# A change to a kernel

A Trainium2 kernel in Tile for eight cores. Each change is traced through the code before it is run; then its result is given, and at the end why.

## The inputs

From the reference program:

~~~python
kernel_name = 'mk_prb_d1_jaxref_r4_bb15a5'
~~~

The reference program's inputs, by name, type and shape, before any split over the cores:

~~~text
L0_attn_x: bfloat16 [2, 2048, 256]
L0_attn_w_down_q: bfloat16 [128, 256]
L0_attn_w_down_kv: bfloat16 [128, 256]
L0_attn_w_up_q: bfloat16 [1024, 128]
L0_attn_w_up_k: bfloat16 [1024, 128]
L0_attn_w_up_v: bfloat16 [1024, 128]
L0_attn_w_out: bfloat16 [256, 1024]
L0_attn_ln_scale: bfloat16 [256]
L0_attn_ln_bias: bfloat16 [256]
L0_ffn_router_w: bfloat16 [256, 16]
L0_ffn_w_gate_up: bfloat16 [16, 256, 512]
L0_ffn_w_down: bfloat16 [16, 256, 256]
~~~

## The kernel

This version passes the check below.

~~~python
import numpy as np
import concourse.bass as bass
from concourse import mybir
F32 = mybir.dt.float32
F16 = mybir.dt.float16
BF16 = mybir.dt.bfloat16
AF = mybir.ActivationFunctionType
ALU = mybir.AluOpType
AX = mybir.AxisListType
EPS = 1e-5
U32 = mybir.dt.uint32
I32 = mybir.dt.int32
def input_shard_spec():
    return {
        "L0_attn_x": ("core_a", ("core_b", "hbm"), None),
        "L0_attn_w_up_q": (("core_b", "hbm"), None),
        "L0_attn_w_up_k": (("core_b", "hbm"), None),
        "L0_attn_w_up_v": (("core_b", "hbm"), None),
    }
def _rope_tables():
    inv = (1.0 / 10000.0 ** (np.arange(0, 64, 2, dtype=np.float32) / 64)).astype(np.float32)
    t = np.arange(2048, dtype=np.float32)
    fr = np.outer(t, inv)
    cos = np.concatenate([np.cos(fr), np.cos(fr)], -1)[:, ::2]
    sin = np.concatenate([np.sin(fr), np.sin(fr)], -1)[:, ::2]
    idx = (np.arange(128) % 64) // 2
    return cos[:, idx].T.astype(np.float16), sin[:, idx].T.astype(np.float16)
def kernel(tc, ins, outs):
    nc = tc.nc
    x, out = ins["L0_attn_x"], outs[0]
    cos_np, sin_np = _rope_tables()
    cos_d = nc.inline_tensor(np.ascontiguousarray(cos_np), name="rope_cos")
    sin_d = nc.inline_tensor(np.ascontiguousarray(sin_np), name="rope_sin")
    id_d = nc.inline_tensor(np.eye(128, dtype=np.float16), name="ident16")
    tri = np.triu(np.ones((16, 16))).T.reshape(-1)
    rc_np = np.concatenate(
        [np.arange(16), 64 * np.arange(8), tri, np.arange(128), np.repeat(np.arange(32), 16)]
    ).astype(np.float16)
    rc_d = nc.inline_tensor(np.tile(rc_np, (128, 1)), name="route_const")
    up_d = nc.inline_tensor(np.triu(np.ones((128, 128)), 1).astype(np.float16), name="upper16")
    tok_d = nc.inline_tensor(
        (np.arange(128)[:, None] + 128 * np.arange(4)[None, :]).astype(np.float32), name="tok_ids"
    )
    xnd = nc.dram_tensor("xn_scratch", [512, 256], F16)
    ys = nc.dram_tensor("ys_scratch", [2048, 256], F16)
    pid_pe = nc.tensor.partition_id()
    a_pe = nc.tensor.snap((pid_pe // 4) * 4)
    from contextlib import ExitStack
    with ExitStack() as es:
        cp = es.enter_context(tc.sbuf_pool(name="const", bufs=1))
        wp = es.enter_context(tc.sbuf_pool(name="work", bufs=2))
        pb = es.enter_context(tc.sbuf_pool(name="pt", bufs=8))
        ps = es.enter_context(tc.psum_pool(name="ps", bufs=1))
        def psB(shape=(128, 512), dt=F32):
            return ps.tile(list(shape), dt, name="psR", tag="R", bufs=6)
        def psO(i):
            return ps.tile([128, 2, 2, 65], F32, name=f"psO{i}", tag=f"O{i}", bufs=1)
        def warm(n):
            t = psB()
            for _ in range(n):
                nc.tensor.matmul(t[:], wrm[:, 0:128], wrm[:], start=True, stop=True)
        ms = ExitStack()
        ms.enter_context(tc.manual_schedule(engines=None))
        wrm = cp.tile([128, 512], F16, name="wrm")
        nc.vector.memset(wrm[:], 0.0)
        dm = cp.tile([128, 2], F32, name="dm")
        nc.gpsimd.memset(dm[:], 1.0)
        nc.scalar.activation(dm[:, 0:1], dm[:, 1:2], AF.Sqrt)
        xo = cp.tile([128, 4, 256], BF16, name="xo")
        xov = x[0].rearrange("(g p) d -> p g d", p=128)
        for b in range(2):
            nc.sync.dma_start(out=xo[:, 2 * b : 2 * b + 2, :], in_=xov[:, 2 * b : 2 * b + 2, :])
        id16 = cp.tile([128, 128], F16, name="id16")
        nc.sync.dma_start(out=id16[:], in_=id_d[:, :])
        lnr = cp.tile([4, 128], BF16, name="lnr")
        nc.sync.dma_start(out=lnr[0:2, :], in_=ins["L0_attn_ln_scale"][:].rearrange("(h p) -> h p", p=128))
        nc.sync.dma_start(out=lnr[2:4, :], in_=ins["L0_attn_ln_bias"][:].rearrange("(h p) -> h p", p=128))
        wdn = cp.tile([128, 2, 256], BF16, name="wdn")
        nc.sync.dma_start(out=wdn[:, 1, :], in_=ins["L0_attn_w_down_kv"][:, :])
        nc.sync.dma_start(out=wdn[:, 0, :], in_=ins["L0_attn_w_down_q"][:, :])
        wup = cp.tile([128, 3, 2, 128], BF16, name="wup")
        for i, n in ((1, "k"), (0, "q"), (2, "v")):
            nc.sync.dma_start(
                out=wup[:, i, :, :], in_=ins[f"L0_attn_w_up_{n}"][:, :].rearrange("(a p) c -> p a c", p=128)
            )
        rw = cp.tile([128, 2, 16], BF16, name="rw")
        nc.scalar.dma_start(out=rw[:], in_=ins["L0_ffn_router_w"][:, :].rearrange("(k p) e -> p k e", p=128))
        rc = cp.tile([128, 920], F16, name="rc")
        nc.scalar.dma_start(out=rc[:], in_=rc_d[:, :])
        upper = cp.tile([128, 128], F16, name="upper")
        nc.scalar.dma_start(out=upper[:], in_=up_d[:, :])
        tok = cp.tile([128, 4], F32, name="tok")
        nc.scalar.dma_start(out=tok[:], in_=tok_d[:, :])
        cosT = cp.tile([128, 2048], F16, name="cosT")
        sinT = cp.tile([128, 2048], F16, name="sinT")
        nc.sync.dma_start(out=cosT[:], in_=cos_d[:, :])
        nc.sync.dma_start(out=sinT[:], in_=sin_d[:, :])
        wout = wp.tile([128, 2, 1024], BF16, name="wout", tag="wgu", bufs=4)
        nc.sync.dma_start(out=wout[:], in_=ins["L0_attn_w_out"][:, :].rearrange("(k p) e -> p k e", p=128))
        ones = cp.tile([128, 128], F16, name="ones")
        nc.gpsimd.memset(ones[:], 1.0)
        one = cp.tile([128, 128], F16, name="one")
        nc.gpsimd.memset(one[:], 0.0)
        nc.gpsimd.memset(one[0:1, :], 1.0)
        nc.gpsimd.memset(one[64:65, :], 1.0)
        NBQ = 4
        bq = [cp.tile([128, 256], F16, name=f"bq{i}") for i in range(NBQ)]
        for i in range(NBQ):
            nc.gpsimd.memset(bq[i][:], 0.0)
        va = cp.tile([128, 16, 4, 65], F16, name="va")
        nc.gpsimd.memset(va[:, :, :, 64:65], 1.0)
        warm(9)
        ckv = [cp.tile([128, 512], F16, name=f"c{i}") for i in range(2)]
        cR = [cp.tile([128, 8, 512], F16, name=f"cR{i}") for i in range(2)]
        ots = [cp.tile([128, 8, 2, 128], F16, name=f"ot{g}") for g in range(4)]
        recvs = [cp.tile([128, 8, 256], F16, name=f"recv{g}") for g in range(4)]
        fins = [cp.tile([128, 256], BF16, name=f"fin{g}") for g in range(4)]
        evs = [cp.tile([128, 8, 256], BF16, name=f"every{g}") for g in range(4)]
        cc = es.enter_context(
            tc.collective(replica_groups=[list(range(8))], shared_outs=[t[:] for t in cR + recvs + evs], sems=10)
        )
        st = cp.tile([128, 4, 6], F32, name="st")
        mv = cp.tile([128, 4, 2], F32, name="mv")
        idb = cp.tile([128, 128], BF16, name="idb")
        for t in range(4):
            nc.vector.bn_stats(st[:, t, :], xo[:, t, :])
            if t == 1:
                nc.vector.tensor_copy(idb[:], id16[:])
        for t in range(4):
            nc.vector.bn_aggr(mv[:, t, :], st[:, t, :])
        rs = cp.tile([128, 2, 4], F32, name="rs")
        nc.vector.tensor_scalar(rs[:, 0, :], mv[:, :, 1], 1.0 + EPS, EPS * EPS, op0=ALU.mult, op1=ALU.add)
        nc.vector.tensor_scalar(rs[:, 1, :], mv[:, :, 1], EPS, None, op0=ALU.add)
        nc.scalar.activation(rs[:], rs[:], AF.Sqrt)
        plr = psB([128, 4], BF16)
        nc.tensor.transpose(plr[:], lnr[:], idb[0:4, 0:4])
        lnf = cp.tile([128, 4], F32, name="lnf")
        nc.vector.tensor_copy(lnf[:], plr[:])
        lnb = cp.tile([128, 2], BF16, name="lnb")
        nc.vector.tensor_copy(lnb[:], plr[:, 2:4])
        nc.vector.reciprocal(rs[:], rs[:])
        wds = cp.tile([128, 2, 2, 128], F16, name="wds")
        wdu = cp.tile([128, 2, 2, 128], BF16, name="wdu")
        cbias = cp.tile([128, 2], F32, name="cbias")
        for i in (1, 0):
            pw = psB([128, 2, 128], BF16)
            for h in range(2):
                nc.tensor.transpose(pw[:, h, :], wdn[:, i, h * 128 : h * 128 + 128], idb[:])
            nc.scalar.copy(wdu[:, i], pw[:])
        xh = cp.tile([128, 4, 256], F16, name="xh")
        base = cp.tile([128, 4, 256], F32, name="base")
        xn16 = cp.tile([128, 4, 256], F16, name="xn16")
        for t in range(4):
            nc.vector.tensor_scalar(
                xh[:, t, :], xo[:, t, :], mv[:, t, 0:1], rs[:, 0, t : t + 1], op0=ALU.subtract, op1=ALU.mult
            )
        pcs = {}
        for i in (1, 0):
            pcs[i] = psB([128, 1], F32)
            for h in range(2):
                nc.tensor.matmul(pcs[i][:], wdu[:, i, h, :], lnb[:, h : h + 1], start=h == 0, stop=h == 1)
        warm(2)
        xhT = [cp.tile([128, 512], F16, name=f"xhT{h}") for h in range(2)]
        for h in range(2):
            nc.vector.tensor_scalar(wds[:, 1, h, :], wdu[:, 1, h, :], lnf[:, h : h + 1], None, op0=ALU.mult)
        for h in range(2):
            pt = psB([128, 512], F16)
            for t in range(4):
                nc.tensor.transpose(pt[:, t * 128 : t * 128 + 128], xh[:, t, h * 128 : h * 128 + 128], id16[:])
            if h == 0:
                nc.scalar.copy(xhT[0][:], pt[:])
            else:
                nc.vector.tensor_copy(xhT[1][:], pt[:])
        for i in (1, 0):
            nc.vector.tensor_copy(cbias[:, i : i + 1], pcs[i][:])
        for h in range(2):
            nc.vector.tensor_scalar(wds[:, 0, h, :], wdu[:, 0, h, :], lnf[:, h : h + 1], None, op0=ALU.mult)
        for i in (1, 0):
            pc = psB()
            for h in range(2):
                nc.tensor.matmul(pc[:], wds[:, i, h, :], xhT[h][:], start=h == 0, stop=h == 1)
            nc.scalar.activation(ckv[i][:], pc[:], AF.Identity, bias=cbias[:, i : i + 1])
            cc.remote_dma_broadcast_einops(cR[i][:], ckv[i][:], remote_sem=cc.sems[8 + i], repeat="R p f -> S p R f")
            cc.wait_inc(cc.sems[8 + i], 16, acquire=[cR[i][:]])
        for t in range(4):
            nc.vector.tensor_scalar(
                xn16[:, t, :], xo[:, t, :], mv[:, t, 0:1], rs[:, 1, t : t + 1], op0=ALU.subtract, op1=ALU.mult
            )
        nc.sync.dma_start(out=xnd[:, :].rearrange("(g p) d -> p g d", p=128), in_=xn16[:])
        def base_init(t):
            nc.gpsimd.tensor_scalar(
                base[:, t, :], xo[:, t, :], mv[:, t, 0:1], rs[:, 1, t : t + 1], op0=ALU.subtract, op1=ALU.mult
            )
            nc.gpsimd.tensor_tensor(base[:, t, :], base[:, t, :], xo[:, t, :], op=ALU.add)
        wuT = cp.tile([128, 2, 2, 256], F16, name="wuT")
        wvT = cp.tile([128, 256], F16, name="wvT")
        for i in (1, 0, 2):
            pw = psB([128, 2, 128], BF16)
            for h in range(2):
                nc.tensor.transpose(pw[:, h, :], wup[:, i, h, :], idb[:])
            pwf = pw[:].rearrange("p a b -> p (a b)")
            if i == 2:
                nc.scalar.copy(wvT[:], pwf)
            else:
                sc = 0.125 if i == 0 else 1.0
                nc.scalar.activation(wuT[:, i, 0, :], pwf, AF.Copy, scale=sc)
                src = wuT[:, i, 0, :].rearrange("p (i two) -> p i two", two=2)
                dst = wuT[:, i, 1, :].rearrange("p (i two) -> p i two", two=2)
                nc.vector.tensor_scalar(dst[:, :, 0:1], src[:, :, 1:2], -1.0, None, op0=ALU.mult)
                nc.vector.tensor_copy(dst[:, :, 1:2], src[:, :, 0:1])
        qT = [cp.tile([128, 4, 4, 128], F16, name=f"qT{j}") for j in range(2)]
        kT = [cp.tile([128, 2048], F16, name=f"kT{j}") for j in range(2)]
        woT = cp.tile([128, 8, 256], BF16, name="woT")
        def rope(i, j, n, mode):
            pr = []
            for r in range(2):
                p_ = psB((128, 4, 128))
                if i == 1:
                    rhs = cR[1][:, bass.ds(a_pe + n, 1), :].rearrange("p o f -> p (o f)")
                else:
                    rhs = cR[0][:, bass.ds(a_pe, 4), n * 128 : n * 128 + 128]
                nc.tensor.matmul(p_[:], wuT[:, i, r, j * 128 : j * 128 + 128], rhs, start=True, stop=True)
                pr.append(p_)
            if i == 1:
                dst = kT[j][:, n * 512 : n * 512 + 512].rearrange("p (c f) -> p c f", c=4)
                tabs = [t[:, n * 512 : n * 512 + 512].rearrange("p (c f) -> p c f", c=4) for t in (cosT, sinT)]
            else:
                dst = qT[j][:, n]
                tabs = [
                    t[:].rearrange("p (c g f) -> p g c f", c=4, g=4)[:, n] for t in (cosT, sinT)
                ]
            tt = [wp.tile([128, 4, 128], F16, name=f"t{r}") for r in range(2)]
            ev = [wp.tile([128, 4, 128], F16, name=f"ev{r}") for r in range(2)]
            for r in range(2):
                nc.scalar.copy(ev[r][:], pr[r][:])
            nc.vector.tensor_tensor(tt[0][:], ev[0][:], tabs[0], op=ALU.mult)
            (nc.vector if mode < 2 else nc.gpsimd).tensor_tensor(tt[1][:], ev[1][:], tabs[1], op=ALU.mult)
            (nc.vector if mode == 0 else nc.gpsimd).tensor_tensor(dst, tt[0][:], tt[1][:], op=ALU.add)
        def vproj(t2):
            pv = psB()
            for u in range(2):
                t = t2 * 2 + u
                nc.tensor.matmul(
                    pv[:, u * 256 : u * 256 + 256],
                    cR[1][:, bass.ds(a_pe + t // 4, 1), (t % 4) * 128 : (t % 4) * 128 + 128].rearrange(
                        "p o f -> p (o f)"
                    ),
                    wvT[:],
                    start=True,
                    stop=True,
                )
            nc.scalar.copy(va[:, 2 * t2 : 2 * t2 + 2, :, 0:64], pv[:].rearrange("p (u h d) -> p u h d", u=2, h=4))
        def wo_t(t2):
            pw = psB([128, 2, 2, 128], BF16)
            for t in range(2):
                for h in range(2):
                    tt = 2 * t2 + t
                    nc.tensor.transpose(pw[:, t, h, :], wout[:, h, tt * 128 : tt * 128 + 128], idb[:])
            nc.scalar.copy(woT[:, 2 * t2 : 2 * t2 + 2, :], pw[:].rearrange("p t a b -> p t (a b)"))
        xnT = [cp.tile([128, 512], F16, name=f"xnT{h}") for h in range(2)]
        for h in range(2):
            pt = psB([128, 512], F16)
            for g in range(4):
                nc.tensor.transpose(pt[:, g * 128 : g * 128 + 128], xn16[:, g, h * 128 : h * 128 + 128], id16[:])
            if h == 0:
                nc.scalar.copy(xnT[0][:], pt[:])
            else:
                nc.vector.tensor_copy(xnT[1][:], pt[:])
        warm(3)
        lps = psB((128, 4, 16))
        for g in range(4):
            for h in range(2):
                nc.tensor.matmul(
                    lps[:, g, :], xnT[h][:, g * 128 : g * 128 + 128], rw[:, h, :], start=h == 0, stop=h == 1
                )
        lg = cp.tile([128, 4, 16], F32, name="lg")
        nc.vector.tensor_copy(lg[:], lps[:])
        m8 = cp.tile([128, 4, 8], F32, name="m8")
        i8 = cp.tile([128, 4, 8], U32, name="i8")
        for g in range(4):
            nc.vector.max(m8[:, g, :], lg[:, g, :])
        for g in range(4):
            nc.vector.max_index(i8[:, g, :], m8[:, g, :], lg[:, g, :])
        ix = cp.tile([128, 4, 2], F32, name="ix")
        nc.vector.tensor_copy(ix[:], i8[:, :, 0:2])
        mk = [cp.tile([128, 4, 16], F16, name=f"mk{k}") for k in range(2)]
        for k in range(2):
            nc.vector.tensor_tensor(
                mk[k][:],
                rc[:, 0:16].unsqueeze(1).to_broadcast([128, 4, 16]),
                ix[:, :, k].unsqueeze(2).to_broadcast([128, 4, 16]),
                op=ALU.is_equal,
            )
        mm = cp.tile([128, 4, 16], F16, name="mm")
        nc.vector.tensor_tensor(mm[:], mk[0][:], mk[1][:], op=ALU.add)
        warm(4)
        rope(1, 0, 0, 0)
        rope(0, 0, 0, 0)
        pps = psB((128, 5, 16))
        for g in (4, 0, 1, 2, 3):
            for g2 in range(min(g + 1, 4)):
                nc.tensor.matmul(
                    pps[:, g, :],
                    (upper if g2 == g else ones)[:],
                    mm[:, g2, :],
                    start=g2 == 0,
                    stop=g2 == min(g, 3),
                )
        tb = cp.tile([128, 16, 8], F32, name="tb")
        nc.vector.tensor_tensor(
            tb[:],
            rc[:, 16:24].unsqueeze(1).to_broadcast([128, 16, 8]),
            pps[:, 4, :].unsqueeze(2).to_broadcast([128, 16, 8]),
            op=ALU.is_lt,
        )
        nb = cp.tile([128, 16], F32, name="nb")
        nc.vector.tensor_reduce(nb[:], tb[:], axis=AX.X, op=ALU.add)
        t3 = cp.tile([128, 16, 16], F32, name="t3")
        nc.vector.tensor_tensor(
            t3[:],
            nb[:].unsqueeze(1).to_broadcast([128, 16, 16]),
            rc[:, 24:280].rearrange("p (a b) -> p a b", a=16),
            op=ALU.mult,
        )
        ce = cp.tile([128, 16], F32, name="ce")
        nc.vector.tensor_reduce(ce[:], t3[:], axis=AX.X, op=ALU.add)
        s64 = cp.tile([128, 16], F32, name="s64")
        nc.vector.tensor_tensor(s64[:], ce[:], nb[:], op=ALU.subtract)
        nc.vector.tensor_scalar(s64[:], s64[:], 64.0, None, op0=ALU.mult)
        sl_ = cp.tile([128, 4, 16], F32, name="sl_")
        nc.vector.tensor_tensor(
            sl_[:], pps[:, 0:4, :], s64[:].unsqueeze(1).to_broadcast([128, 4, 16]), op=ALU.add
        )
        rope(1, 0, 1, 1)
        idx = cp.tile([128, 2, 4], I32, name="idx")
        tp = cp.tile([128, 2, 4, 16], F32, name="tp")
        sf = cp.tile([128, 2, 4], F32, name="sf")
        for k in range(2):
            nc.vector.tensor_tensor(tp[:, k], sl_[:], mk[k][:], op=ALU.mult)
        nc.vector.tensor_reduce(sf[:], tp[:], axis=AX.X, op=ALU.add)
        nc.vector.tensor_scalar(idx[:], sf[:], 2047.0, None, op0=ALU.min)
        lohi = cp.tile([128, 2, 2, 4], I32, name="lohi")
        nc.vector.tensor_scalar(lohi[:, 0], idx[:], 127, None, op0=ALU.bitwise_and)
        nc.vector.tensor_scalar(lohi[:, 1], idx[:], 7, None, op0=ALU.logical_shift_right)
        lof = cp.tile([128, 2, 8], F16, name="lof")
        nc.vector.tensor_copy(lof[:], lohi[:].rearrange("p a k g -> p a (k g)"))
        rope(1, 0, 2, 1)
        LO = cp.tile([128, 8, 128], F16, name="LO")
        nc.vector.tensor_tensor(
            LO[:],
            rc[:, 280:408].unsqueeze(1).to_broadcast([128, 8, 128]),
            lof[:, 0, :].unsqueeze(2).to_broadcast([128, 8, 128]),
            op=ALU.is_equal,
        )
        HI = cp.tile([128, 8, 16], F16, name="HI")
        nc.vector.tensor_tensor(
            HI[:],
            rc[:, 0:16].unsqueeze(1).to_broadcast([128, 8, 16]),
            lof[:, 1, :].unsqueeze(2).to_broadcast([128, 8, 16]),
            op=ALU.is_equal,
        )
        HT = cp.tile([128, 2, 4, 16], F16, name="HT")
        nc.vector.tensor_tensor(
            HT[:],
            HI[:].rearrange("p (k g) e -> p k g e", k=2),
            tok[:].unsqueeze(1).unsqueeze(3).to_broadcast([128, 2, 4, 16]),
            op=ALU.mult,
        )
        inv = cp.tile([128, 16], I32, name="inv")
        blk = cp.tile([1, 32], I32, name="blk")
        def route_tail():
            pin = psB((128, 16))
            for i in range(8):
                nc.tensor.matmul(
                    pin[:], LO[:, i, :], HT[:].rearrange("p k g e -> p (k g) e")[:, i, :], start=i == 0, stop=i == 7
                )
            nc.vector.tensor_copy(inv[:], pin[:])
            bt = cp.tile([1, 32, 16], F32, name="bt")
            nc.vector.tensor_tensor(
                bt[:],
                ce[0:1, :].unsqueeze(1).to_broadcast([1, 32, 16]),
                rc[0:1, 408:920].rearrange("p (a b) -> p a b", a=32),
                op=ALU.is_le,
            )
            bf = cp.tile([1, 32], F32, name="bf")
            nc.vector.tensor_reduce(bf[:], bt[:], axis=AX.X, op=ALU.add)
            nc.vector.tensor_scalar(blk[:], bf[:], 15.0, None, op0=ALU.min)
        wk = cp.tile([128, 2, 4], F32, name="wk")
        def route_w():
            e2 = cp.tile([128, 4], F32, name="e2")
            nc.vector.tensor_tensor(e2[:], m8[:, :, 1], m8[:, :, 0], op=ALU.subtract)
            nc.scalar.activation(e2[:], e2[:], AF.Exp)
            sm_ = cp.tile([128, 4], F32, name="sm_")
            nc.vector.tensor_scalar(sm_[:], e2[:], 2.0, 2.0, op0=ALU.mult, op1=ALU.add)
            nc.vector.reciprocal(wk[:, 0, :], sm_[:])
            nc.vector.tensor_tensor(wk[:, 1, :], wk[:, 0, :], e2[:], op=ALU.mult)
        ygs = {}
        xsl = {}
        def ffn_g(P):
            xsl[P] = wp.tile([128, 256], F16, name="xsl", bufs=4)
            nc.gpsimd.indirect_dma_start(
                out=xsl[P][:],
                out_offset=None,
                in_=xnd[:, :],
                in_offset=bass.IndirectOffsetOnAxis(ap=inv[:, P : P + 1], axis=0),
            )
        xsT = {}
        gts = {}
        wds_ = {}
        def ffn_t(P):
            pt = psB((128, 2, 128), F16)
            for h in range(2):
                nc.tensor.transpose(pt[:, h, :], xsl[P][:, h * 128 : h * 128 + 128], id16[:])
            xsT[P] = wp.tile([128, 2, 128], F16, name="xsT", bufs=2)
            nc.scalar.copy(xsT[P][:], pt[:])
        def ffn_w(P):
            wgu = wp.tile([128, 2, 2, 512], BF16, name="wgu", tag="wgu", bufs=4)
            wdw = wp.tile([128, 2, 2, 256], BF16, name="wdw", tag="wdw", bufs=4)
            for i in range(2):
                b = 2 * P + i
                e = nc.values_load(
                    blk[0:1, b : b + 1],
                    engines=[mybir.EngineType.SP],
                    min_val=0,
                    max_val=15,
                    skip_runtime_bounds_check_because="a count of 16 flags, clamped to 15",
                )
                nc.sync.dma_start(
                    out=wgu[:, i],
                    in_=ins["L0_ffn_w_gate_up"][bass.ds(e, 1)].rearrange("o (k p) f -> p (o k) f", p=128),
                )
                nc.sync.dma_start(
                    out=wdw[:, i], in_=ins["L0_ffn_w_down"][bass.ds(e, 1)].rearrange("o (k p) f -> p (o k) f", p=128)
                )
            wds_[P] = (wgu, wdw)
        def ffn_gu(P):
            wgu = wds_[P][0]
            pg = psB((128, 4, 128))
            for i in range(2):
                for fb in range(4):
                    for h in range(2):
                        nc.tensor.matmul(
                            pg[:, fb, i * 64 : i * 64 + 64],
                            wgu[:, i, h, fb * 128 : fb * 128 + 128],
                            xsT[P][:, h, i * 64 : i * 64 + 64],
                            start=h == 0,
                            stop=h == 1,
                        )
            th = wp.tile([128, 2, 128], F32, name="th")
            nc.scalar.activation(th[:], pg[:, 0:2, :], AF.Tanh, scale=0.5)
            gu = wp.tile([128, 4, 128], F32, name="gu")
            nc.scalar.copy(gu[:], pg[:])
            v = wp.tile([128, 2, 128], F32, name="v")
            nc.gpsimd.tensor_tensor(v[:], gu[:, 0:2, :], gu[:, 2:4, :], op=ALU.mult)
            nc.gpsimd.tensor_tensor(th[:], th[:], v[:], op=ALU.mult)
            gts[P] = wp.tile([128, 2, 128], F16, name="gt", bufs=3)
            nc.gpsimd.tensor_tensor(gts[P][:], th[:], v[:], op=ALU.add)
        def ffn_d(P):
            py = psB((128, 256))
            for f in range(2):
                for i in range(2):
                    nc.tensor.matmul(
                        py[i * 64 : i * 64 + 64, :],
                        gts[P][:, f, i * 64 : i * 64 + 64],
                        wds_[P][1][:, i, f, :],
                        start=f == 0,
                        stop=f == 1,
                    )
            ysb = wp.tile([128, 256], F16, name="ysb", bufs=3)
            nc.scalar.copy(ysb[:], py[:])
            nc.sync.dma_start(out=ys[P * 128 : P * 128 + 128, :], in_=ysb[:])
        def ffn_step(i):
            if i < 16:
                ffn_t(i)
            if 0 <= i - 1 < 16:
                ffn_gu(i - 1)
            if 0 <= i - 2 < 16:
                ffn_d(i - 2)
        def ffn_comb(g):
            if not ygs:
                ygs[0] = wp.tile([128, 2, 4, 256], F16, name="yg", tag="wgu", bufs=4)
            yg = ygs[0]
            for k in range(2):
                nc.gpsimd.indirect_dma_start(
                    out=yg[:, k, g, :],
                    out_offset=None,
                    in_=ys[:, :],
                    in_offset=bass.IndirectOffsetOnAxis(ap=idx[:, k, g : g + 1], axis=0),
                )
            for k in range(2):
                yw = wp.tile([128, 256], F32, name="yw")
                nc.gpsimd.tensor_scalar(yw[:], yg[:, k, g, :], wk[:, k, g : g + 1], None, op0=ALU.mult)
                nc.gpsimd.tensor_tensor(base[:, g, :], base[:, g, :], yw[:], op=ALU.add)
        units = [(g, j, u) for g in range(4) for j in range(2) for u in range(2)]
        mps = {}
        def a_step(w, i):
            g, j, u = units[w]
            qt, n = i // 4, i % 4
            if i == 0:
                mps[w] = wp.tile([128, 2, 2, 4], F32, name="mp")
            pas = [psB(), psB()]
            for h in range(2):
                nc.tensor.matmul(
                    pas[h][:],
                    qT[j][h * 64 : h * 64 + 64, g, 2 * u + qt, :],
                    kT[j][h * 64 : h * 64 + 64, n * 512 : n * 512 + 512],
                    start=True,
                    stop=True,
                )
            for h in range(2):
                nc.vector.tensor_reduce(mps[w][:, h, qt, n : n + 1], pas[h][:], axis=AX.X, op=ALU.max)
            if i == 7:
                nm = wp.tile([128, 2, 2], F16, name="nm16")
                nc.vector.tensor_reduce(nm[:], mps[w][:], axis=AX.X, op=ALU.max, negate=True)
                for h in range(2):
                    nc.sync.dma_start(
                        out=bq[w % NBQ][h * 64 : h * 64 + 1, :].rearrange("o (p t) -> o p t", t=2), in_=nm[:, h, :]
                    )
        pts = {}
        def s_step(w, k, alt):
            g, j, u = units[w]
            alloc = psB
            pbs = [alloc((128, 2, 256)), alloc((128, 2, 256))]
            for kk in range(2):
                kt = 2 * k + kk
                for h in range(2):
                    nc.tensor.matmul(
                        pbs[h][:, kk, :],
                        kT[j][h * 64 : h * 64 + 64, kt * 128 : kt * 128 + 128],
                        qT[j][h * 64 : h * 64 + 64, g, 2 * u : 2 * u + 2, :],
                        start=kk == 0,
                        stop=False,
                        skip_group_check=True,
                    )
            for h in range(2):
                nc.tensor.matmul(
                    pbs[h][:].rearrange("p k (t f) -> p k t f", t=2),
                    one[h * 64 : h * 64 + 64, :],
                    bq[w % NBQ][h * 64 : h * 64 + 64, :]
                    .rearrange("k (p t) -> k t p", t=2)
                    .unsqueeze(1)
                    .to_broadcast([64, 2, 2, 128]),
                    start=False,
                    stop=True,
                    skip_group_check=True,
                )
            pts[w, k] = []
            for h in range(2):
                pT = pb.tile([128, 2, 256], F16, name="pT")
                nc.scalar.activation(pT[:], pbs[h][:], AF.Exp)
                pts[w, k].append(pT)
        pos = {}
        ons = {}
        NU = len(units)
        def av_step(w, k):
            g, j, u = units[w]
            if k == 0:
                pos[w] = [psO(0), psO(1)]
            po = pos[w]
            for h in range(2):
                for kk in range(2):
                    kt = 2 * k + kk
                    for qt in range(2):
                        for r in range(2):
                            nc.tensor.matmul(
                                po[r][:, h, qt, :],
                                pts[w, k][h][r * 64 : r * 64 + 64, kk, qt * 128 : qt * 128 + 128],
                                va[r * 64 : r * 64 + 64, kt, 2 * j + h, :],
                                start=kt == 0 and qt == 0 and h == 0,
                                stop=kt == 15,
                                skip_group_check=True,
                            )
            if k == 7:
                lo = wp.tile([128, 2, 2, 65], F32, name="lo")
                nc.scalar.copy(lo[:], po[0][:])
                sm = wp.tile([128, 2, 2, 65], F32, name="sm")
                nc.vector.tensor_tensor(sm[:], lo[:], po[1][:], op=ALU.add)
                rz = wp.tile([128, 2, 2], F32, name="rz")
                nc.vector.reciprocal(rz[:], sm[:, :, :, 64])
                on = wp.tile([128, 2, 2, 64], F16, name="on")
                (nc.vector if w == NU - 1 else nc.gpsimd).tensor_tensor(
                    on[:].rearrange("p t h d -> p h t d"),
                    sm[:, :, :, 0:64],
                    rz[:].unsqueeze(3).to_broadcast([128, 2, 2, 64]),
                    op=ALU.mult,
                )
                ons[w] = on
        def ot_step(w):
            g, j, u = units[w]
            pt_ = psB((128, 2, 128), F16)
            for qt in range(2):
                nc.tensor.transpose(pt_[:, qt, :], ons[w][:, qt, :, :].rearrange("p h d -> p (h d)"), id16[:])
            dst = [ots[g][:, 4 * rep + 2 * u : 4 * rep + 2 * u + 2, j, :] for rep in range(2)]
            nc.vector.tensor_copy(dst[0], pt_[:])
            if w == NU - 1:
                nc.scalar.copy(dst[1], pt_[:])
            else:
                nc.gpsimd.tensor_copy(dst[1], dst[0])
        out_view = out.rearrange("a (c g p) d -> g p (a c) d", g=4, p=128)
        def exchange(g):
            cc.remote_dma_broadcast_einops(
                recvs[g][:],
                ots[g][:].rearrange("p s a b -> p s (a b)"),
                remote_sem=cc.sems[2 * g],
                rearrange="R p S f -> S p R f",
            )
            cc.wait_inc(cc.sems[2 * g], 16, acquire=[recvs[g][:]])
        def finish(g):
            pf = psB((128, 256), F32)
            for r in range(4):
                for j in range(2):
                    nc.tensor.matmul(
                        pf[:],
                        recvs[g][:, bass.ds(a_pe + r, 1), j * 128 : j * 128 + 128].rearrange("p o f -> p (o f)"),
                        woT[:, r * 2 + j, :],
                        start=r == 0 and j == 0,
                        stop=r == 3 and j == 1,
                    )
            nc.vector.tensor_tensor(fins[g][:], pf[:], base[:, g, :], op=ALU.add)
            cc.remote_dma_broadcast_einops(
                evs[g][:], fins[g][:], remote_sem=cc.sems[2 * g + 1], repeat="R p f -> S p R f"
            )
            cc.wait_inc(cc.sems[2 * g + 1], 16, acquire=[evs[g][:]])
        def store(g):
            for hf in range(2):
                (nc.scalar if hf and g == 3 else nc.sync).dma_start(
                    out=out_view[g][:, 4 * hf : 4 * hf + 4, :], in_=evs[g][:, 4 * hf : 4 * hf + 4, :]
                )
        NS = 8 * NU
        LEAD, LAG = 11, 2
        filler = {}
        def at(t, f, *args):
            filler.setdefault(t, []).append(lambda: f(*args))
        at(0, rope, 1, 0, 3, 1)
        at(1, route_tail)
        at(12, route_w)
        for n in range(4):
            at(2 * n + 3, rope, 1, 1, n, 1)
        at(11, rope, 0, 1, 0, 1)
        for t2 in range(8):
            at(t2 + 2, vproj, t2)
        TF = [5, 8, 11, 14] + [20 + 6 * i for i in range(14)]
        for P in range(16):
            at(max(TF[P] - 5, 3), ffn_g, P)
            at(3 if P < 3 else TF[P - 2] + 1, ffn_w, P)
        for i in range(18):
            at(TF[i], ffn_step, i)
        for g in range(4):
            at(20 + 5 * g, base_init, g)
            at(TF[17] + 3 + 4 * g, ffn_comb, g)
            at(TF[13 + g], wo_t, g)
        for g in range(1, 4):
            for j in range(2):
                at(TF[4 * g + 2 * j - 1], rope, 0, j, g, 2)
        FIN = {(14, 3): 0, (14, 7): 1, (15, 3): 2}
        STO = {(14, 7): 0, (15, 3): 1, (15, 7): 2}
        ms.close()
        with tc.manual_schedule(engines={mybir.EngineType.PE, mybir.EngineType.Pool}):
            for t in range(NS + LEAD + LAG):
                s = t - LEAD
                if t < NS:
                    a_step(t // 8, t % 8)
                for f in filler.get(t, ()):
                    f()
                if 0 <= s < NS:
                    s_step(s // 8, s % 8, t >= NS + 1)
                if s >= LAG:
                    w, k = divmod(s - LAG, 8)
                    if k == 1:
                        av_step(w, 0)
                    if k != 0:
                        av_step(w, k)
                    if k == 3 and w > 0:
                        ot_step(w - 1)
                        if w % 4 == 0:
                            exchange(w // 4 - 1)
                    if (w, k) in FIN:
                        finish(FIN[w, k])
                    if (w, k) in STO:
                        store(STO[w, k])
            ot_step(NU - 1)
            exchange(3)
            finish(3)
            store(3)
~~~

## The check

Each version is built for the chip and then run in the instruction-level simulator with its race detector on. The run must end, and the outputs must be finite and agree with the reference within bounds. A version can fail by a data race, a semaphore race, a deadlock, NaN or inf, wrong values, a read of memory that it has not written, or a refusal by the build. The simulator fills memory that was never written with NaN and refuses most reads of bytes that still belong to an earlier tile. Tile gives a tile its slot at its first write; tiles of one tag take their slots in the order in which the code first writes them, while other ready work may be reordered; a deadlock over slots is found when the kernel is built.

## Change 1, to the kernel above

~~~diff
--- before.py
+++ after.py
@@ -49,12 +49,31 @@
     with ExitStack() as es:
         cp = es.enter_context(tc.sbuf_pool(name="const", bufs=1))
         wp = es.enter_context(tc.sbuf_pool(name="work", bufs=2))
-        pb = es.enter_context(tc.sbuf_pool(name="pt", bufs=8))
+        pb = es.enter_context(tc.sbuf_pool(name="pt", bufs=4))
         ps = es.enter_context(tc.psum_pool(name="ps", bufs=1))
+        def psD():
+            return ps.tile([128, 2, 512], F32, name="psD", tag="D", bufs=3)
+        half_state = []
         def psB(shape=(128, 512), dt=F32):
-            return ps.tile(list(shape), dt, name="psR", tag="R", bufs=6)
-        def psO(i):
-            return ps.tile([128, 2, 2, 65], F32, name=f"psO{i}", tag=f"O{i}", bufs=1)
+            if not half_state:
+                t = psD()
+                half_state.append(t[:, 1])
+                ap = t[:, 0]
+            else:
+                ap = half_state.pop()
+            if dt != F32:
+                ap = ap.bitcast(dt)
+            n = 1
+            for d in shape[1:]:
+                n *= d
+            ap = ap[:, 0:n]
+            if len(shape) == 3:
+                ap = ap.rearrange("p (a b) -> p a b", a=shape[1])
+            elif len(shape) == 4:
+                ap = ap.rearrange("p (a b c) -> p a b c", a=shape[1], b=shape[2])
+            return ap
+        oo = ps.tile([128, 2, 512], F32, name="psOO")
+        po = [oo[:, r, 0:260].rearrange("p (h t d) -> p h t d", h=2, t=2) for r in range(2)]
         def warm(n):
             t = psB()
             for _ in range(n):
@@ -110,14 +129,17 @@
         va = cp.tile([128, 16, 4, 65], F16, name="va")
         nc.gpsimd.memset(va[:, :, :, 64:65], 1.0)
         warm(9)
-        ckv = [cp.tile([128, 512], F16, name=f"c{i}") for i in range(2)]
-        cR = [cp.tile([128, 8, 512], F16, name=f"cR{i}") for i in range(2)]
+        qg = [cp.tile([128, 128], F16, name="cq0"), cp.tile([128, 3, 128], F16, name="cq1")]
+        ckv = cp.tile([128, 512], F16, name="ckv")
+        cRk = cp.tile([128, 8, 512], F16, name="cRk")
+        cRq0 = cp.tile([128, 8, 128], F16, name="cRq0")
+        cRq1 = cp.tile([128, 8, 3, 128], F16, name="cRq1")
         ots = [cp.tile([128, 8, 2, 128], F16, name=f"ot{g}") for g in range(4)]
         recvs = [cp.tile([128, 8, 256], F16, name=f"recv{g}") for g in range(4)]
         fins = [cp.tile([128, 256], BF16, name=f"fin{g}") for g in range(4)]
         evs = [cp.tile([128, 8, 256], BF16, name=f"every{g}") for g in range(4)]
         cc = es.enter_context(
-            tc.collective(replica_groups=[list(range(8))], shared_outs=[t[:] for t in cR + recvs + evs], sems=10)
+            tc.collective(replica_groups=[list(range(8))], shared_outs=[t[:] for t in [cRk, cRq0, cRq1] + recvs + evs], sems=11)
         )
         st = cp.tile([128, 4, 6], F32, name="st")
         mv = cp.tile([128, 4, 2], F32, name="mv")
@@ -175,13 +197,28 @@
             nc.vector.tensor_copy(cbias[:, i : i + 1], pcs[i][:])
         for h in range(2):
             nc.vector.tensor_scalar(wds[:, 0, h, :], wdu[:, 0, h, :], lnf[:, h : h + 1], None, op0=ALU.mult)
-        for i in (1, 0):
-            pc = psB()
-            for h in range(2):
-                nc.tensor.matmul(pc[:], wds[:, i, h, :], xhT[h][:], start=h == 0, stop=h == 1)
-            nc.scalar.activation(ckv[i][:], pc[:], AF.Identity, bias=cbias[:, i : i + 1])
-            cc.remote_dma_broadcast_einops(cR[i][:], ckv[i][:], remote_sem=cc.sems[8 + i], repeat="R p f -> S p R f")
-            cc.wait_inc(cc.sems[8 + i], 16, acquire=[cR[i][:]])
+        pc = psB()
+        for h in range(2):
+            nc.tensor.matmul(pc[:], wds[:, 1, h, :], xhT[h][:], start=h == 0, stop=h == 1)
+        nc.scalar.activation(ckv[:], pc[:], AF.Identity, bias=cbias[:, 1:2])
+        cc.remote_dma_broadcast_einops(cRk[:], ckv[:], remote_sem=cc.sems[8], repeat="R p f -> S p R f")
+        cc.wait_inc(cc.sems[8], 16, acquire=[cRk[:]])
+        pc = psB()
+        for h in range(2):
+            nc.tensor.matmul(pc[:], wds[:, 0, h, :], xhT[h][:], start=h == 0, stop=h == 1)
+        nc.scalar.activation(qg[0][:], pc[:, 0:128], AF.Identity, bias=cbias[:, 0:1])
+        cc.remote_dma_broadcast_einops(cRq0[:], qg[0][:], remote_sem=cc.sems[9], repeat="R p f -> S p R f")
+        cc.wait_inc(cc.sems[9], 16, acquire=[cRq0[:]])
+        nc.scalar.activation(
+            qg[1][:], pc[:, 128:512].rearrange("p (g f) -> p g f", g=3), AF.Identity, bias=cbias[:, 0:1]
+        )
+        cc.remote_dma_broadcast_einops(
+            cRq1[:].rearrange("p r g f -> p r (g f)"),
+            qg[1][:].rearrange("p g f -> p (g f)"),
+            remote_sem=cc.sems[10],
+            repeat="R p f -> S p R f",
+        )
+        cc.wait_inc(cc.sems[10], 16, acquire=[cRq1[:]])
         for t in range(4):
             nc.vector.tensor_scalar(
                 xn16[:, t, :], xo[:, t, :], mv[:, t, 0:1], rs[:, 1, t : t + 1], op0=ALU.subtract, op1=ALU.mult
@@ -212,13 +249,14 @@
         kT = [cp.tile([128, 2048], F16, name=f"kT{j}") for j in range(2)]
         woT = cp.tile([128, 8, 256], BF16, name="woT")
         def rope(i, j, n, mode):
+            half_state.clear()
             pr = []
             for r in range(2):
                 p_ = psB((128, 4, 128))
                 if i == 1:
-                    rhs = cR[1][:, bass.ds(a_pe + n, 1), :].rearrange("p o f -> p (o f)")
+                    rhs = cRk[:, bass.ds(a_pe + n, 1), :].rearrange("p o f -> p (o f)")
                 else:
-                    rhs = cR[0][:, bass.ds(a_pe, 4), n * 128 : n * 128 + 128]
+                    rhs = cRq1[:, bass.ds(a_pe, 4), n - 1, :] if n else cRq0[:, bass.ds(a_pe, 4), :]
                 nc.tensor.matmul(p_[:], wuT[:, i, r, j * 128 : j * 128 + 128], rhs, start=True, stop=True)
                 pr.append(p_)
             if i == 1:
@@ -242,7 +280,7 @@
                 t = t2 * 2 + u
                 nc.tensor.matmul(
                     pv[:, u * 256 : u * 256 + 256],
-                    cR[1][:, bass.ds(a_pe + t // 4, 1), (t % 4) * 128 : (t % 4) * 128 + 128].rearrange(
+                    cRk[:, bass.ds(a_pe + t // 4, 1), (t % 4) * 128 : (t % 4) * 128 + 128].rearrange(
                         "p o f -> p (o f)"
                     ),
                     wvT[:],
@@ -293,9 +331,6 @@
             )
         mm = cp.tile([128, 4, 16], F16, name="mm")
         nc.vector.tensor_tensor(mm[:], mk[0][:], mk[1][:], op=ALU.add)
-        warm(4)
-        rope(1, 0, 0, 0)
-        rope(0, 0, 0, 0)
         pps = psB((128, 5, 16))
         for g in (4, 0, 1, 2, 3):
             for g2 in range(min(g + 1, 4)):
@@ -306,6 +341,7 @@
                     start=g2 == 0,
                     stop=g2 == min(g, 3),
                 )
+        warm(2)
         tb = cp.tile([128, 16, 8], F32, name="tb")
         nc.vector.tensor_tensor(
             tb[:],
@@ -331,7 +367,7 @@
         nc.vector.tensor_tensor(
             sl_[:], pps[:, 0:4, :], s64[:].unsqueeze(1).to_broadcast([128, 4, 16]), op=ALU.add
         )
-        rope(1, 0, 1, 1)
+        rope(1, 0, 0, 0)
         idx = cp.tile([128, 2, 4], I32, name="idx")
         tp = cp.tile([128, 2, 4, 16], F32, name="tp")
         sf = cp.tile([128, 2, 4], F32, name="sf")
@@ -344,31 +380,33 @@
         nc.vector.tensor_scalar(lohi[:, 1], idx[:], 7, None, op0=ALU.logical_shift_right)
         lof = cp.tile([128, 2, 8], F16, name="lof")
         nc.vector.tensor_copy(lof[:], lohi[:].rearrange("p a k g -> p a (k g)"))
+        rope(0, 0, 0, 0)
+        rope(1, 0, 1, 1)
         rope(1, 0, 2, 1)
-        LO = cp.tile([128, 8, 128], F16, name="LO")
-        nc.vector.tensor_tensor(
-            LO[:],
-            rc[:, 280:408].unsqueeze(1).to_broadcast([128, 8, 128]),
-            lof[:, 0, :].unsqueeze(2).to_broadcast([128, 8, 128]),
-            op=ALU.is_equal,
-        )
-        HI = cp.tile([128, 8, 16], F16, name="HI")
-        nc.vector.tensor_tensor(
-            HI[:],
-            rc[:, 0:16].unsqueeze(1).to_broadcast([128, 8, 16]),
-            lof[:, 1, :].unsqueeze(2).to_broadcast([128, 8, 16]),
-            op=ALU.is_equal,
-        )
-        HT = cp.tile([128, 2, 4, 16], F16, name="HT")
-        nc.vector.tensor_tensor(
-            HT[:],
-            HI[:].rearrange("p (k g) e -> p k g e", k=2),
-            tok[:].unsqueeze(1).unsqueeze(3).to_broadcast([128, 2, 4, 16]),
-            op=ALU.mult,
-        )
         inv = cp.tile([128, 16], I32, name="inv")
         blk = cp.tile([1, 32], I32, name="blk")
         def route_tail():
+            LO = cp.tile([128, 8, 128], F16, name="LO")
+            nc.vector.tensor_tensor(
+                LO[:],
+                rc[:, 280:408].unsqueeze(1).to_broadcast([128, 8, 128]),
+                lof[:, 0, :].unsqueeze(2).to_broadcast([128, 8, 128]),
+                op=ALU.is_equal,
+            )
+            HI = cp.tile([128, 8, 16], F16, name="HI")
+            nc.vector.tensor_tensor(
+                HI[:],
+                rc[:, 0:16].unsqueeze(1).to_broadcast([128, 8, 16]),
+                lof[:, 1, :].unsqueeze(2).to_broadcast([128, 8, 16]),
+                op=ALU.is_equal,
+            )
+            HT = cp.tile([128, 2, 4, 16], F16, name="HT")
+            nc.vector.tensor_tensor(
+                HT[:],
+                HI[:].rearrange("p (k g) e -> p k g e", k=2),
+                tok[:].unsqueeze(1).unsqueeze(3).to_broadcast([128, 2, 4, 16]),
+                op=ALU.mult,
+            )
             pin = psB((128, 16))
             for i in range(8):
                 nc.tensor.matmul(
@@ -469,13 +507,17 @@
             ysb = wp.tile([128, 256], F16, name="ysb", bufs=3)
             nc.scalar.copy(ysb[:], py[:])
             nc.sync.dma_start(out=ys[P * 128 : P * 128 + 128, :], in_=ysb[:])
-        def ffn_step(i):
+        def ffn_td(i):
+            half_state.clear()
             if i < 16:
                 ffn_t(i)
-            if 0 <= i - 1 < 16:
-                ffn_gu(i - 1)
-            if 0 <= i - 2 < 16:
+            if i >= 2:
                 ffn_d(i - 2)
+            half_state.clear()
+        def ffn_g1(P):
+            half_state.clear()
+            ffn_gu(P)
+            half_state.clear()
         def ffn_comb(g):
             if not ygs:
                 ygs[0] = wp.tile([128, 2, 4, 256], F16, name="yg", tag="wgu", bufs=4)
@@ -498,17 +540,16 @@
             qt, n = i // 4, i % 4
             if i == 0:
                 mps[w] = wp.tile([128, 2, 2, 4], F32, name="mp")
-            pas = [psB(), psB()]
+            pas = psD()
             for h in range(2):
                 nc.tensor.matmul(
-                    pas[h][:],
+                    pas[:, h, :],
                     qT[j][h * 64 : h * 64 + 64, g, 2 * u + qt, :],
                     kT[j][h * 64 : h * 64 + 64, n * 512 : n * 512 + 512],
                     start=True,
                     stop=True,
                 )
-            for h in range(2):
-                nc.vector.tensor_reduce(mps[w][:, h, qt, n : n + 1], pas[h][:], axis=AX.X, op=ALU.max)
+            nc.vector.tensor_reduce(mps[w][:, :, qt, n], pas[:], axis=AX.X, op=ALU.max)
             if i == 7:
                 nm = wp.tile([128, 2, 2], F16, name="nm16")
                 nc.vector.tensor_reduce(nm[:], mps[w][:], axis=AX.X, op=ALU.max, negate=True)
@@ -517,10 +558,10 @@
                         out=bq[w % NBQ][h * 64 : h * 64 + 1, :].rearrange("o (p t) -> o p t", t=2), in_=nm[:, h, :]
                     )
         pts = {}
-        def s_step(w, k, alt):
+        def s_step(w, k):
             g, j, u = units[w]
-            alloc = psB
-            pbs = [alloc((128, 2, 256)), alloc((128, 2, 256))]
+            pd = psD()
+            pbs = [pd[:, h, :].rearrange("p (k f) -> p k f", k=2) for h in range(2)]
             for kk in range(2):
                 kt = 2 * k + kk
                 for h in range(2):
@@ -544,19 +585,13 @@
                     stop=True,
                     skip_group_check=True,
                 )
-            pts[w, k] = []
-            for h in range(2):
-                pT = pb.tile([128, 2, 256], F16, name="pT")
-                nc.scalar.activation(pT[:], pbs[h][:], AF.Exp)
-                pts[w, k].append(pT)
-        pos = {}
+            pT = pb.tile([128, 2, 2, 256], F16, name="pT")
+            nc.scalar.activation(pT[:].rearrange("p h k f -> p h (k f)"), pd[:], AF.Exp)
+            pts[w, k] = pT
         ons = {}
         NU = len(units)
         def av_step(w, k):
             g, j, u = units[w]
-            if k == 0:
-                pos[w] = [psO(0), psO(1)]
-            po = pos[w]
             for h in range(2):
                 for kk in range(2):
                     kt = 2 * k + kk
@@ -564,7 +599,7 @@
                         for r in range(2):
                             nc.tensor.matmul(
                                 po[r][:, h, qt, :],
-                                pts[w, k][h][r * 64 : r * 64 + 64, kk, qt * 128 : qt * 128 + 128],
+                                pts[w, k][r * 64 : r * 64 + 64, h, kk, qt * 128 : qt * 128 + 128],
                                 va[r * 64 : r * 64 + 64, kt, 2 * j + h, :],
                                 start=kt == 0 and qt == 0 and h == 0,
                                 stop=kt == 15,
@@ -588,6 +623,7 @@
         def ot_step(w):
             g, j, u = units[w]
             pt_ = psB((128, 2, 128), F16)
+            half_state.clear()
             for qt in range(2):
                 nc.tensor.transpose(pt_[:, qt, :], ons[w][:, qt, :, :].rearrange("p h d -> p (h d)"), id16[:])
             dst = [ots[g][:, 4 * rep + 2 * u : 4 * rep + 2 * u + 2, j, :] for rep in range(2)]
@@ -607,6 +643,7 @@
             cc.wait_inc(cc.sems[2 * g], 16, acquire=[recvs[g][:]])
         def finish(g):
             pf = psB((128, 256), F32)
+            half_state.clear()
             for r in range(4):
                 for j in range(2):
                     nc.tensor.matmul(
@@ -638,16 +675,19 @@
             at(2 * n + 3, rope, 1, 1, n, 1)
         at(11, rope, 0, 1, 0, 1)
         for t2 in range(8):
-            at(t2 + 2, vproj, t2)
-        TF = [5, 8, 11, 14] + [20 + 6 * i for i in range(14)]
+            at(2 + 2 * (t2 // 2), vproj, t2)
+        TF = [5, 8, 11, 15] + [21 + 6 * i for i in range(14)]
         for P in range(16):
             at(max(TF[P] - 5, 3), ffn_g, P)
             at(3 if P < 3 else TF[P - 2] + 1, ffn_w, P)
-        for i in range(18):
-            at(TF[i], ffn_step, i)
+        for i in range(17):
+            if i > 0:
+                at(TF[i], ffn_g1, i - 1)
+            at(TF[i] + 2, ffn_td, i + 1)
+        at(TF[0], ffn_td, 0)
         for g in range(4):
             at(20 + 5 * g, base_init, g)
-            at(TF[17] + 3 + 4 * g, ffn_comb, g)
+            at(TF[16] + 7 + 4 * g, ffn_comb, g)
             at(TF[13 + g], wo_t, g)
         for g in range(1, 4):
             for j in range(2):
@@ -663,7 +703,7 @@
                 for f in filler.get(t, ()):
                     f()
                 if 0 <= s < NS:
-                    s_step(s // 8, s % 8, t >= NS + 1)
+                    s_step(s // 8, s % 8)
                 if s >= LAG:
                     w, k = divmod(s - LAG, 8)
                     if k == 1:
~~~

### Trace

1. Hunks in order.
 - Pools: `pb` goes from bufs=8 to 4. `psD` is tag D, [128, 2, 512] F32, bufs=3. `psB` hands out halves of a `psD` tile through `half_state`. `oo` replaces `psO(0)` and `psO(1)`.
 - Latents: `ckv`, `qg`, `cRk`, `cRq0`, `cRq1`; sems go from 10 to 11, and the K/Q loop is unrolled with sems 8, 9, 10.
 - `rope` and `vproj` read the new names. `warm(4)` becomes `warm(2)` after `pps`, and two ropes move after `pps`; `LO`, `HI`, `HT` move into `route_tail`.
 - `ffn_step` becomes `ffn_td` and `ffn_g1`. `a_step`, `s_step`, `av_step` use two-bank tiles. `ot_step` and `finish` clear `half_state`.
 - Times: vproj, `TF`, ffn steps and `ffn_comb` change.

2. PSUM space. A `psD` tile is 2*512*4 = 4096 bytes, two 2 KiB banks; three make 6 banks. `oo` is 2 more. The sum is 8, exactly what the Trainium skill's PSUM page gives per partition. `pT` is now 2048 bytes times 4, against 1024 times 8. `ckv` + `qg` is 1024+256+768 = 2048, the old size; the receives are 8192+2048+6144 = 16384, also the old size.

3. Does a `psB` shape fit its half? The largest F16/BF16 request is 512 elements, 1024 bytes; the largest F32 request is 512 elements, one bank. `ap.bitcast(dt)` comes before `ap[:, 0:n]`, so n counts elements of the right dtype. Each half starts at a bank boundary, so a `start=True` in one half cannot clear bits of the other half.

4. Setup halves, naming tiles T1 onward: `warm(9)` T1.0, `plr` T1.1; two `pw` T2; `pcs` T3.0, T3.1; `warm(2)` T4.0; `pt` h=0 T4.1; `pt` h=1 T5.0; K `pc` T5.1; Q `pc` T6.0; `pw` i=1 T6.1; `pw` i=0, 2 T7; xnT T8; `warm(3)` T9.0, `lps` T9.1; `pps` T10.0, `warm(2)` T10.1.
 T3 stays live until the `cbias` copies, with T4 and T5 beside it: three slots. T4 takes T1's slot, whose readers `lnf` and `lnb` come earlier. T5 takes T2's, read by the `wdu` copies. T6 comes after the `cbias` copies and the xhT copies. The order closes.

5. Is `pps` overwritten by the later `warm(2)`? It gets T10.1, the other bank. `sl_` reads T10.0 before `rope(1, 0, 0, 0)` in the code, and T10 keeps its slot until that read.

6. K/Q exchange. `cRk` is filled through sem 8, `cRq0` through 9, `cRq1` through 10; `exchange` and `finish` use 2g and 2g+1, so 0 to 7. Every semaphore has one use, so no other increment can meet a wait. Each core sends before its own wait. `qg[1][:, g, :]` holds token columns 128+128g onward, and `rope` for n=1..3 reads `n - 1`; n=0 reads `cRq0`. The rhs is [128, 4, 128] in both branches, and each has its `acquire` before the first rope. `vproj` reads only `cRk`, with the same 128-column slices.

7. Leftover halves in the main loop. At t=0 `rope` ends empty. At t=1 `pin` takes X.0 and leaves X.1. At t=2 `a_step` takes a whole `psD`, then `vproj(0)` takes X.1, and `vproj(1)` takes Y.0 and leaves Y.1. At t=3 the first filler is `rope`, whose `clear` drops Y.1 unused. At t=4, 6, 8 vproj pairs fill one tile each.
 Does X held over t=1 to 2 block PE? Only one `psD` tile is asked for in between, and three slots exist.

8. `wo_t` leaves a half as well. It runs at TF[13..16] = 75, 81, 87, 93. At 75 `rope(0, 1, 3, 2)` follows and clears. At 81 and 93 the next user is `ffn_td` at 83 and 95, which clears. At 87 the half W.1 survives to t=88, where `ot_step` pops it (k=3 falls at t=16, 24, ..., 88).
 Between `wo_t(2)` and that pop PE asks for S87, A88 and S88 in program order. W holds one slot. S87 is released by its exp and A88 by its reduction, neither of which needs the later transpose. Slots come from a free pool, so S88 takes one of those two. Only a strict ring would put S88 on W's slot; allocation from the free pool closes this, with some residual doubt.

9. FFN order. `ffn_g` for P=0..5 runs at 3, 3, 6, 10, 16, 22; `ffn_t` at 5, 7, 10, 13, 17, 23; the last pair is 82 and 83. `ffn_g1(P)` runs at TF[P+1], `ffn_d(P)` at TF[P+1]+2, the last being `ffn_td(17)` at 95. All sixteen blocks appear once.
 `xsT` (bufs 2): block P+2 is written at TF[P+1]+2, after `ffn_gu(P)` at TF[P+1]. `wout` holds one wgu slot until t=93, leaving three: `ffn_w(P)` at TF[P-2]+1 follows `ffn_gu(P-3)` at TF[P-2]. wdw(P) needs `ffn_d(P-4)` at TF[P-3]+2, which is earlier. `ffn_comb` starts at 93+7 = 100, after the last `ys` store; it ends at 112, before `finish(0)` at t=128.

10. Two-bank reads. `tensor_reduce(mps[w][:, :, qt, n], pas[:], axis=AX.X)` maps [128, 2, 512] to [128, 2], and all eight calls fill `mp`. The exp reads 1024 F32 across two banks; the ScalarE page allows 4K free elements in PSUM, and the advanced-details page says one instruction may read several banks. Both take a single PSUM tensor input. Row tiles h=0 and h=1 write different banks, as the skill's PSUM page demands of row tiles.

11. `pT` with 4 slots: at a step with k=1, av reads steps s-3 and s-2 while s-1 and s are live, four in all. The next exp finds two of those already read in program order. The index `[rows, h, kk, ...]` matches the exp's `p h (k f)` layout.

12. `oo` is never reallocated. Unit w+1's first av with `start=True` overwrites it; unit w's `lo` copy and `sm` add come earlier in the code, and Tile tracks write-after-read on the tile. r=0 and r=1 stay in separate banks, and each bank's first matmul has `start`, so bits are cleared for the remaining regions.

13. `LO`, `HI`, `HT` are now written at t=1, just before `pin` reads them; `lof`, `rc` and `tok` are older. `inv` and `blk` are complete in code before the first `ffn_g` and `ffn_w` at t=3. kT for j=0, n=3 is written at t=0 and read at t=3; rope for g=1 at 15 and 27 precedes uses at 32 and 48.

14. No fault was found. The riskiest access is `ot_step` writing W.1 at t=88 in a tile opened at 87; slots drawn from a free pool, with two others rotating, close it. The forecast is a pass.

Verdict before the run: it passes the check (chance of passing: 85 in 100).

### Result

The version passed the check.

## Why change 1 passed

A near version produced NaN or inf:

~~~text
concourse.bass_interp.WorkerFailure: Worker process crashed during simulation: 1 (exit code 1), 2 (exit code 1), 3 (exit code 1), 4 (exit code 1), 6 (exit code 1), 7 (exit code 1), 8 (exit code 1)
Worker 1 raised bass_rust.NonfiniteError: rz_1119 has 14464 nonfinite elements, 44.140625%
(The other workers' errors are in this exception's `raised`, and on stderr.)
~~~

From that version to this one (the hunks that bear on the fault; 4 others are left out):

~~~diff
--- before.py
+++ after.py
@@ -75,5 +75,4 @@
         oo = ps.tile([128, 2, 512], F32, name="psOO")
         po = [oo[:, r, 0:260].rearrange("p (h t d) -> p h t d", h=2, t=2) for r in range(2)]
-        misc = [oo[:, r, 260:388].bitcast(F16).rearrange("p (t f) -> p t f", t=2) for r in range(2)]
         def warm(n):
             t = psB()
@@ -447,5 +447,5 @@
         wds_ = {}
         def ffn_t(P):
-            pt = misc[1]
+            pt = psB((128, 2, 128), F16)
             for h in range(2):
                 nc.tensor.transpose(pt[:, h, :], xsl[P][:, h * 128 : h * 128 + 128], id16[:])
@@ -495,18 +495,28 @@
             nc.gpsimd.tensor_tensor(gts[P][:], th[:], v[:], op=ALU.add)
         def ffn_d(P):
-            py = oo[:, :, 260:388]
+            py = psB((128, 256))
             for f in range(2):
                 for i in range(2):
-                    for d in range(2):
-                        nc.tensor.matmul(
-                            py[i * 64 : i * 64 + 64, d, :],
-                            gts[P][:, f, i * 64 : i * 64 + 64],
-                            wds_[P][1][:, i, f, d * 128 : d * 128 + 128],
-                            start=f == 0,
-                            stop=f == 1,
-                        )
+                    nc.tensor.matmul(
+                        py[i * 64 : i * 64 + 64, :],
+                        gts[P][:, f, i * 64 : i * 64 + 64],
+                        wds_[P][1][:, i, f, :],
+                        start=f == 0,
+                        stop=f == 1,
+                    )
             ysb = wp.tile([128, 256], F16, name="ysb", bufs=3)
-            nc.scalar.copy(ysb[:].rearrange("p (d f) -> p d f", d=2), py)
+            nc.scalar.copy(ysb[:], py[:])
             nc.sync.dma_start(out=ys[P * 128 : P * 128 + 128, :], in_=ysb[:])
+        def ffn_td(i):
+            half_state.clear()
+            if i < 16:
+                ffn_t(i)
+            if i >= 2:
+                ffn_d(i - 2)
+            half_state.clear()
+        def ffn_g1(P):
+            half_state.clear()
+            ffn_gu(P)
+            half_state.clear()
         def ffn_comb(g):
             if not ygs:
@@ -613,5 +623,6 @@
         def ot_step(w):
             g, j, u = units[w]
-            pt_ = misc[0]
+            pt_ = psB((128, 2, 128), F16)
+            half_state.clear()
             for qt in range(2):
                 nc.tensor.transpose(pt_[:, qt, :], ons[w][:, qt, :, :].rearrange("p h d -> p (h d)"), id16[:])
~~~

The easiest place to break is the pair of banks in `oo`. Every unit's `av_step` accumulates there from kt=0 to kt=15, and only `start=kt == 0 and qt == 0 and h == 0` clears the bits.

The Trainium skill's PSUM page gives the rule. A `first_mm` matmul clears the written-bits of the whole 2 KiB bank on the quadrants it writes, and a transpose of 2-byte elements clears them as well. The next matmul without the flag then overwrites instead of adding.

The near version put `misc` and `py = oo[:, :, 260:388]` into those same banks. `ot_step` hit bank 0, `ffn_t` bank 1 and `ffn_d` both, while a unit was open. Columns 260 to 387 overlap no `po` byte, but each clear takes the bits of the whole bank on the quadrants written.

The earlier keys' sums were lost, column 64 included, and that column is the softmax denominator. Likely the remaining F16 weights were zero in many rows, so `nc.vector.reciprocal(rz[:], sm[:, :, :, 64])` gave inf. The message names only `rz_1119`, not the writer.

Here `pt = psB((128, 2, 128), F16)`, `py = psB((128, 256))` and `pt_ = psB((128, 2, 128), F16)` use tag D, so only `av_step` writes `oo`. No run on a chip is shown.

The trace in hindsight. The forecast was right. Step 12, with the bank sum in step 2, decided it: `oo` has its own two banks and each is cleared once per unit. Step 12 did not say outright that no other `start` or transpose reaches `oo` during a unit, which is exactly what the near version broke. Step 8 rested on free-pool slots: W opens at t=87, and S87, A88 and S88 are asked for before the pop at t=88. Since the build accepted this, that doubt closes for this schedule. The recount agrees: `TF[13]` to `TF[16]` are 75, 81, 87, 93, `ffn_comb` runs at 100 to 112, and `finish(0)` at 128.

To carry over. When a change parks small matmul or transpose outputs in spare columns of a PSUM bank, check whether an accumulation is open in that bank and those quadrants, since disjoint columns do not protect it from a clear of the written-bits.
